# A change to a kernel

A Trainium2 kernel in raw Bass for eight cores. Each change is traced through the code before it is run; then its result is given, and at the end why.

## The inputs

From the reference program:

~~~python
kernel_name = 'mk_recurrent_d1_jaxref_2048_cbf732'
def setup_inputs(seed: int = 0):
    np.random.seed(seed)
    _w = jnp.asarray
    def _L0_attn_setup():
        import jax, jax.numpy as jnp
        import numpy as np
        D_MODEL = 2048
        NHEAD = 16
        LN_EPS = 1e-05
        key = jax.random.key(seed)
        ks = jax.random.split(key, 6)
        scale = 1.0 / np.sqrt(D_MODEL)
        return {'x': jax.random.normal(ks[0], (4, 4096, D_MODEL), dtype=jnp.float32), 'Wq': jax.random.normal(ks[1], (D_MODEL, D_MODEL), dtype=jnp.float32) * scale, 'Wv': jax.random.normal(ks[2], (D_MODEL, D_MODEL), dtype=jnp.float32) * scale, 'Wg': jax.random.normal(ks[3], (D_MODEL, D_MODEL), dtype=jnp.float32) * scale, 'Wo': jax.random.normal(ks[4], (D_MODEL, D_MODEL), dtype=jnp.float32) * scale, 'beta': jnp.full((NHEAD,), -0.2, dtype=jnp.float32), 'ln_g': jnp.ones((D_MODEL,), dtype=jnp.float32), 'ln_b': jnp.zeros((D_MODEL,), dtype=jnp.float32)}
    _L0_attn_in = _L0_attn_setup()
    def _L0_ffn_setup():
        import jax, jax.numpy as jnp
        import numpy as np
        DIM = 2048
        INNER = 4 * DIM
        EPS = 1e-05
        def simple_rms_norm(x):
            d = x.shape[-1]
            n = jnp.linalg.norm(x, axis=-1, keepdims=True)
            return x / jnp.maximum(n, 1e-12) * jnp.sqrt(jnp.asarray(d, x.dtype))
        def activation_quant(x):
            scale = 127.0 / jnp.clip(jnp.max(jnp.abs(x), axis=-1, keepdims=True), EPS)
            return jnp.clip(jnp.round(x * scale), -128, 127) / scale
        def weight_quant(w):
            scale = 1.0 / jnp.clip(jnp.mean(jnp.abs(w)), EPS)
            return jnp.clip(jnp.round(w * scale), -1, 1) / scale
        def ste(x, q):
            return x + jax.lax.stop_gradient(q - x)
        def bitlinear158(x, w):
            xn = simple_rms_norm(x)
            xq = ste(xn, activation_quant(xn))
            wq = ste(w, weight_quant(w))
            return jnp.einsum('bsi,oi->bso', xq, wq)
        key = jax.random.key(seed)
        k1, k2, k3 = jax.random.split(key, 3)
        x = jax.random.normal(k1, (4, 2048, DIM), dtype=jnp.float32)
        w1 = jax.random.normal(k2, (INNER, DIM), dtype=jnp.float32) * DIM ** (-0.5)
        w2 = jax.random.normal(k3, (DIM, INNER), dtype=jnp.float32) * INNER ** (-0.5)
        return {'x': x, 'w1': w1, 'w2': w2}
    _L0_ffn_in = _L0_ffn_setup()
    _d = {
        "L0_attn_x": _L0_attn_in["x"],
        "L0_attn_Wq": _L0_attn_in["Wq"],
        "L0_attn_Wv": _L0_attn_in["Wv"],
        "L0_attn_Wg": _L0_attn_in["Wg"],
        "L0_attn_Wo": _L0_attn_in["Wo"],
        "L0_attn_beta": _L0_attn_in["beta"],
        "L0_attn_ln_g": _L0_attn_in["ln_g"],
        "L0_attn_ln_b": _L0_attn_in["ln_b"],
        "L0_ffn_w1": _L0_ffn_in["w1"],
        "L0_ffn_w2": _L0_ffn_in["w2"],
    }
    _x0 = _d["L0_attn_x"]
    _d["L0_attn_x"] = jax.random.normal(jax.random.fold_in(jax.random.key(seed), 1), (2, 16384, 2048), dtype=_x0.dtype)
    del _x0
    return _d
~~~

## The kernel

This version passes the check below. Parts that the changes do not touch are left out, as marked.

~~~python
import numpy as np
import ml_dtypes
import concourse.bass as bass
import concourse.mybir as mybir
from concourse.bass_utils import run_bass_kernel_spmd
from contextlib import ExitStack
F32 = mybir.dt.float32
BF16 = mybir.dt.bfloat16
FP16 = mybir.dt.float16
FP8 = mybir.dt.float8e4
AF = mybir.ActivationFunctionType
ALU = mybir.AluOpType
AX = mybir.AxisListType
D = 2048
INNER = 8192
NCORE = 8
TOK = 4096
PREF = 12288
NPT = PREF // 128
LN_EPS = 1e-5
SQD = 45.254833995939045
SQI = 90.50966799187809
OFF = 1536.0
MAGIC = 12582912.0
AMIN = 1e-5 * 1e-12 * LN_EPS ** 0.5 / SQD
TWO25, TWO50 = 2.0 ** 25, 2.0 ** 50
Q, GV, GG, GO = 0, 1, 2, 3
NRING = 5
NPF = 11
# ... lines 30 to 32 left out
ORDER = (P1, P2, P6, P5, P7, P4, P3)
SLOT = {P1: 0, P2: 1, P3: 2, P6: 3, P5: 4, P7: 5, P4: 6}
STAGES = ((0, Q), (0, GG), (0, GV), (0, GO), (1, Q), (1, GV), (1, GG), (1, GO))
ABS1 = {(0, GV): 40, (1, Q): 24}
QUANT1 = {(1, Q): 16, (1, GV): 10, (1, GG): 8, (1, GO): 30}
ABS2 = {(1, GV): 16, (1, GG): 16}
NABS2F, DQ = 32, 16
class Tally:
    def __init__(self, sem, table):
        self.sem, self.n, self.table = sem, 0, table
    def up(self, *name, k=1):
        self.n += k
        if name:
            self.table[name] = self.n
        return k
    def mark(self, *name):
        self.table[name] = self.n
    def at(self, *name):
        return self.table.get(name, 1)
def share(total, s, steps=64):
    return range(total * s // steps, total * (s + 1) // steps)
def base_of(table, stage):
    return sum(table.get(k, 0) for k in STAGES[:STAGES.index(stage)])
# ... lines 56 to 66 left out
def q0_steps():
    return [(c, n) for n in range(4) for c in range(4)] + [(c, n) for c in range(4, 16) for n in range(4)]
def steps(hf, st):
    if hf == 0 and st == Q:
        return q0_steps()
    if hf == 0 and st == GV:
        return [(c, 2 * hp + n) for hp in range(2) for c in range(16) for n in range(2)]
    return [(c, n) for c in range(16) for n in range(4)]
def pieces():
    out = []
    for hf, st in STAGES:
        out += [(hf, st, q) for q in range(32 if (hf, st) == (0, GV) else 16)]
    return out
PIECES = pieces()
RING = {p: r for r, p in enumerate(PIECES)}
def piece_at(hf, st, s):
    return RING[hf, st, s // 2 if (hf, st) == (0, GV) else s // 4]
def out_order(hf):
    if hf == 0:
        first = [(o, t) for t8 in (0, 8) for o in (0, 1) for t in range(t8, t8 + 8, 2)]
        return first + [(o, t) for o in (2, 3) for t in range(0, 16, 2)]
    return [(o, t) for o in range(4) for t in range(0, 16, 2)]
def turn_pair(j):
    return 10 + j * 18 // 15
def weight_slots():
    slot, before, held, nxt = [], [], {}, 0
    for r, (hf, st, q) in enumerate(PIECES):
# ... lines 94 to 104 left out
def pair_tiles(g):
    tb, p = divmod(g, 4)
    return 8 * tb + p, 8 * tb + 4 + p
def build():
    tables = {}
    _program(bass.Bass("TRN2", target_bir_lowering=False), tables)
    nc = bass.Bass("TRN2", target_bir_lowering=False)
    _program(nc, tables)
    return nc
def _program(nc, tables):
    def dt(name, shape, dtyp, kind):
        return nc.dram_tensor(name, shape, dtyp, kind=kind).ap()
# ... lines 117 to 134 left out
    with ExitStack() as ctx:
        base = (nc.sbuf_base + 63) // 64 * 64
        spot = [0]
        def at(name, width, dtyp, off):
            return nc.alloc_sbuf_tensor_at(name, [128, width], dtyp, offset=base + off)
        OX, OY, ORING, OZ, OP, OBG, OWP, OSM = 0, 65536, 131072, 151552, 167936, 176128, 192512, 205824
# ... lines 141 to 170 left out
        T1 = [at(f"T1_{p}", 2048, FP16, 14336 * p) for p in range(4)]
        T2 = [at(f"T2_{p}", 2048, FP16, 14336 * p + 4096) for p in range(4)]
        S1 = [at(f"S1_{p}", 1024, FP16, 14336 * p + 8192) for p in range(4)]
        S2 = [at(f"S2_{p}", 1024, FP16, 14336 * p + 10240) for p in range(4)]
        S4 = [at(f"S4_{p}", 1024, FP16, 14336 * p + 12288) for p in range(4)]
        spots = ([57344, 61440] + [OZ + 4096 * i for i in (2, 3, 0, 1)] + [OY + 4096 * i for i in range(5)] + [OP, OP + 4096])
        wf = [at(f"wf{i}", 4096, FP8, spots[i]) for i in range(NW1)]
        u = [at(f"u{i}", 2048, F32, 86016 + 8192 * i) for i in range(4)]
        m1s = [at(f"m1s{i}", 512, F32, 118784 + 2048 * i) for i in range(2)]
        u3s = [at(f"u3s{i}", 512, F32, 122880 + 2048 * i) for i in range(2)]
        u2s = [at(f"u2s{i}", 512, F32, 126976 + 2048 * i) for i in range(4)]
        h = [at(f"h{i}", 2048, BF16, 135168 + 4096 * i) for i in range(3)]
        hsq = at("hsq", 1024, BF16, 147456)
        HM = at("HM", 256, F32, 149504)
        HS = at("HS", 256, F32, 150528)
        R1 = [at(f"R1_{p}", 8192, FP16, 57344 * p) for p in range(2)]
        R2 = [at(f"R2_{p}", 8192, FP16, 57344 * p + 16384) for p in range(2)]
        V1 = [at(f"V1_{p}", 4096, FP16, 57344 * p + 32768) for p in range(2)]
        V2 = [at(f"V2_{p}", 4096, FP16, 57344 * p + 40960) for p in range(2)]
        V4 = [at(f"V4_{p}", 4096, FP16, 57344 * p + 49152) for p in range(2)]
        hs = [at(f"hs{i}", 4096, BF16, 114688 + 8192 * i) for i in range(3)]
        hq = [at(f"hq{i}", 4096, FP16, 114688 + 8192 * i) for i in range(3)]
        wg = [at(f"wg{i}", 4096, FP8, 139264 + 4096 * i) for i in range(NW2)]
        n1s = [at(f"n1s{i}", 512, F32, 172032 + 2048 * i) for i in range(2)]
        n2s = [at(f"n2s{i}", 512, F32, 176128 + 2048 * i) for i in range(2)]
        cb = [at(f"cb{i}", 512, F32, 180224 + 2048 * i) for i in range(8)]
        xres = [at(f"xres{i}", 512, F32, 196608 + 2048 * i) for i in range(3)]
        sin = [at(f"sin{i}", 512, BF16, 202752 + 1024 * i) for i in range(3)]
        def small(name, width, dtyp=F32):
            size = {F32: 4, BF16: 2, FP16: 2}[dtyp]
            t = at(name, width, dtyp, OSM + spot[0])
            spot[0] += (width * size + 31) // 32 * 32
            return t
        idb = small("idb", 128, BF16)
        idh = small("idh", 128, FP16)
        ones = small("ones", 128)
        iota = small("iota", 1)
        onb = small("onb", 128, BF16)
        beta = small("beta", 16)
        lng = small("lng", 16)
        lnb = small("lnb", 16)
        lam = small("lam", 16)
        lnl = small("lnl", 16)
        expb = small("expb", 16)
        carry = small("carry", 16)
        zT = small("zT", 256, BF16)
        absw = small("absw", 128)
        RS = small("RS", 32)
        AM = small("AM", 32)
        VX = small("VX", 32)
        E1 = small("E1", 32)
        AH = small("AH", 32)
        E2 = small("E2", 32)
        fh = small("fh", 96)
        bst = small("bst", 24)
        mv = [small(f"mv{i}", 2) for i in range(2)]
        lx = small("lx", 1)
        aq = small("aq", 2)
        pst = small("pst", 24)
        pmv = [small(f"pmv{i}", 8) for i in range(2)]
        psx = [small(f"psx{i}", 2) for i in range(2)]
        prs = [small(f"prs{i}", 8) for i in range(2)]
        E4 = small("E4", 64)
        L4 = small("L4", 64)
        BASE = [small(f"BASE{i}", 64, BF16) for i in range(2)]
        zsum = small("zsum", 8)
        cons = small("cons", 2)
        wcol = small("wcol", 8)
        assert OSM + spot[0] <= 212800, spot[0]
        ps = [ctx.enter_context(nc.psum_tensor(f"ps{i}", [128, 512], F32)) for i in range(8)]
        psb = [t.bitcast(BF16) for t in ps]
        psh = [t.bitcast(FP16) for t in ps]
        def tally(name):
            return Tally(ctx.enter_context(nc.semaphore(name)), tables.setdefault(name, {}))
        T = tally("t_done")
        V = tally("v_done")
        S = tally("s_done")
        G = tally("g_done")
        CL = tally("consts_loaded")
        XS = [[tally(f"x_loaded{k}_{i}") for i in range(len(xs[k]))] for k in range(2)]
        XQ = [[tally(f"xq_stored{k}_{i}") for i in range(2)] for k in range(2)]
        PF = [tally(f"pref_loaded{i}") for i in range(NPF)]
        BG = [tally(f"bg_loaded{i}") for i in range(2)]
        BF = [tally(f"bg_loaded_f{i}") for i in range(2)]
        RG = [tally(f"ring_loaded{i}") for i in range(NRING + 8)]
        QS = [tally(f"quant_stored{i}") for i in range(2)]
        GS = [tally(f"gate_stored{i}") for i in range(2)]
        GL = [tally(f"gate_loaded{i}") for i in range(8)]
        SS = [tally(f"s_stored{i}") for i in range(4)]
        TL = [tally(f"pair_loaded{i}") for i in range(8)]
        WF = [tally(f"w1_loaded{i}") for i in range(NW1)]
        HD = [tally(f"h_stored{i}") for i in range(3)]
        HL = [tally(f"h_loaded{i}") for i in range(3)]
        WG = [tally(f"w2_loaded{i}") for i in range(NW2)]
        XR = [tally(f"res_loaded{i}") for i in range(3)]
        SI = [tally(f"s_loaded{i}") for i in range(3)]
        OS = [tally(f"out_stored{i}") for i in range(8)]
        OB = ((0, 1), (2, 3), (4, 5), (6, 7))
        XB = ((2, 4), (4, 6))
        def xn_at(c, n):
            return xn[:, 2048 * c + 512 * n:2048 * c + 512 * n + 512]
        def y_at(c, n):
            return y[:, 2048 * c + 512 * n:2048 * c + 512 * n + 512]
        def tok(t, n):
            return t[:, 512 * n:512 * n + 512]
        def col(t, i):
            return t[:, i:i + 1]
        def of(lists, i):
            k = i // 16
            return lists[k][(i - 16 * k) % len(lists[k])]
        def lag(lists, i):
            k = i // 16
            return i - len(lists[k]) if i - 16 * k >= len(lists[k]) else None
        tasks = {}
        order_bg = []
        for hf, st in STAGES:
            for s in range(64):
                for t in weight_tasks(hf, st, s):
                    tasks.setdefault((hf, st, s), []).append((len(order_bg),) + t)
                    order_bg.append(t)
        for d in range(64):
            for t in ([("a", 96 + u) for u in share(NABS2F, d, DQ)] if d < DQ
                      else [("q", 64 + u) for u in share(64, d - DQ, 64 - DQ)]):
                tasks.setdefault(("f1", d), []).append((len(order_bg),) + t)
                order_bg.append(t)
        g_half1 = min(t[0][0] for k, t in tasks.items() if k[0] == 1)
        def bg_loaded(g):
            return (BG if g < tasks[("f1", 0)][0][0] else BF)[g % 2]
        def bg_free(b, g):
            if g >= 2:
                if order_bg[g - 2][0] == "a":
                    b.wait_ge(S.sem, S.at("bg", g - 2))
                else:
                    b.wait_ge(V.sem, V.at("bg", g - 2))
        def units_of(piece):
            return [(QS[j % 2], QS[j % 2].at("u", j)) for j in (8 * piece + 6, 8 * piece + 7)]
        def sync(b):
            def load_x(i):
                k, before = i // 16, lag(xs, i)
                if before is not None:
                    b.wait_ge(V.sem, V.at("xqm", before))
                    b.wait_ge(S.sem, S.at("xnm", before))
                elif k == 1:
                    b.wait_ge(V.sem, V.at("yg", 0, 63))
                t = of(XS, i)
                b.dma_start(out=of(xs, i)[:, :], in_=x_d[128 * i:128 * i + 128, :]).then_inc(t.sem, t.up("x", i, k=16))
            def store_xq(i):
                b.wait_ge(S.sem, S.at("xqe", i, 1))
                t = of(XQ, i)
                b.dma_start(out=xq_d[i], in_=of(xqT, i)[:, :]).then_inc(t.sem, t.up("xq", i, k=16))
            def load_bg(g, unit):
                bg_free(b, g)
                if g < 2:
                    b.wait_ge(T.sem, T.at("pz", NPT // 4 - 1))
                elif g in (g_half1, g_half1 + 1):
                    b.wait_ge(T.sem, T.at("mm", 0, GO, 63))
                b.dma_start(out=bg[g % 2][:, :], in_=w12_d[unit]).then_inc(bg_loaded(g).sem, bg_loaded(g).up("bg", g, k=16))
            def load_pair(g):
                tb, p = divmod(g, 4)
                for k, i in enumerate(pair_tiles(g)):
                    if tb > 0:
                        b.wait_ge(T.sem, T.at("pfree", g - 4))
                    elif k == 0:
                        b.wait_ge(T.sem, T.at("mm", 1, GG, 63))
                    t = of(XQ, i)
                    b.wait_ge(t.sem, t.at("xq", i))
                    dst = (T1, T2)[k][p]
                    b.dma_start(out=dst[:, :], in_=xq_d[i]).then_inc(TL[2 * p + k].sem, TL[2 * p + k].up("t", g, k=16))
            for i in range(3):
                load_x(i)
            for i in range(16):
                if i + 3 < 16:
                    load_x(i + 3)
                store_xq(i)
            for s in range(1, 64, 2):
                k = s // 2 % 2
                b.wait_ge(S.sem, S.at("ev", 0, GG, s))
                b.dma_start(out=g_d[s // 4, :, 1024 * (s // 2 % 2):1024 * (s // 2 % 2) + 1024], in_=gst[k][:, :]
                            ).then_inc(GS[k].sem, GS[k].up("g", s, k=16))
            def load_gate(q):
                c, n = q % 16, q // 16
                if q >= 8:
                    b.wait_ge(V.sem, V.at("yg", 0, q - 8))
                if q == 0:
                    b.wait_ge(T.sem, T.at("pz", NPT // 4 - 1))
                    b.wait_ge(T.sem, T.at("ztr"))
                    for k in range(2):
                        b.wait_ge(GS[k].sem, GS[k].at("g", 61 + 2 * k))
                b.dma_start(out=gl[q % 8][:, :], in_=g_d[c, :, 512 * n:512 * n + 512]
                            ).then_inc(GL[q % 8].sem, GL[q % 8].up("g", q, k=16))
            for hf, st in STAGES:
                for s in range(64):
                    if (hf, st, s) == (1, GO, 8):
                        for g in range(4):
                            load_pair(g)
                    for g, kind, unit in tasks.get((hf, st, s), ()):
                        load_bg(g, unit)
                    if (hf, st) == (0, GV) and s >= 32:
                        load_gate(s - 32)
                if (hf, st) == (0, GV):
                    for q in range(32, 64):
                        load_gate(q)
                    load_x(16)
                    load_x(17)
                    for i in range(16, 32):
                        if i + 2 < 32:
                            load_x(i + 2)
                        store_xq(i)
            def load_w1(w):
                ic, k = (w // 7) % 8, w % 7
                if w >= NW1:
                    b.wait_ge(T.sem, T.at("wfree", w - NW1))
                elif w >= 11:
                    for i in range(4):
                        b.wait_ge(SS[i].sem, SS[i].at("s", 1, 60 + i))
                elif w >= 4:
                    b.wait_ge(T.sem, T.at("mm", 1, GO, 63))
                elif w >= 2:
                    b.wait_ge(T.sem, T.at("blk", RING[1, GO, 8]))
                if w < 56:
                    for t, v in units_of(ic):
                        b.wait_ge(t.sem, v)
                b.dma_start(out=wf[w % NW1][:, :], in_=wq1_d[ic, SLOT[ORDER[k]]]
                            ).then_inc(WF[w % NW1].sem, WF[w % NW1].up("w", w, k=16))
            nw = 0
            for chunk in range(32):
                tb, ic = divmod(chunk, 8)
                while nw < 7 * chunk + 7:
                    if tb > 0 and ic == 0 and nw == 7 * chunk + 6:
                        load_pair(4 * tb)
                        load_pair(4 * tb + 1)
                    load_w1(nw)
                    nw += 1
                if tb > 0 and ic == 0:
                    load_pair(4 * tb + 2)
                    load_pair(4 * tb + 3)
            for j in (126, 127):
                b.wait_ge(QS[j % 2].sem, QS[j % 2].at("u", j))
            def load_h(g):
                blk, q = divmod(g, 8)
                k, pr, half = q // 4, (q // 2) % 2, q % 2
                t = pair_tiles(2 * blk + pr)[k]
                if g >= 3:
                    b.wait_ge(T.sem, T.at("ht", 4 * (g - 3) + 3))
                else:
                    b.wait_ge(V.sem, V.at("hmx", 63, 1, 1))
                    b.wait_ge(S.sem, S.at("sq", 63, 1, 1))
                if g == 2:
                    b.wait_ge(HD[0].sem, HD[0].at("h", 63, 0))
                if q == 0:
                    d = min(63, 16 * ((2 * blk + 1) // 4) + 15)
                    for dd in (d - 1, d):
                        for pp in range(2):
                            i = (2 * dd + pp) % 3
                            b.wait_ge(HD[i].sem, HD[i].at("h", dd, pp))
                b.dma_start(out=hs[g % 3][:, :], in_=h_d[128 * t:128 * t + 128, 4096 * half:4096 * half + 4096]
                            ).then_inc(HL[g % 3].sem, HL[g % 3].up("h", g, k=16))
            def piece_of(tc):
                blk, jj = divmod(tc, 32)
                if jj >= 24:
                    return 56 * blk + (jj - 24) // 2
                return 56 * (blk - 1) + 28 + (8 + jj // 2 if jj < 16 else 24 + (jj - 16) // 2)
            for g in range(3):
                load_h(g)
            follow = {}
            for g in range(11, 64):
                follow.setdefault(piece_of(4 * (g - 3) + 3) + NW2, []).append(g)
            for v in range(8 * 56):
                if v == NW2:
                    for g in range(3, 11):
                        load_h(g)
                if v >= NW2:
                    b.wait_ge(T.sem, T.at("vfree", v - NW2))
                else:
                    b.wait_ge(S.sem, S.at("sq", 63, 1, 1))
                    b.wait_ge(V.sem, V.at("hmx", 63, 1, 1))
                    b.wait_ge(T.sem, T.at(P3, 63, 1))
                    if v == 2:
                        b.wait_ge(V.sem, V.at("hn2"))
                op, k, kp = (v // 28) % 2, (v // 4) % 7, v % 4
                b.dma_start(out=wg[v % NW2][:, :], in_=wq2_d[op, SLOT[ORDER[k]], kp]
                            ).then_inc(WG[v % NW2].sem, WG[v % NW2].up("w", v, k=16))
                for g in follow.get(v, ()):
                    load_h(g)
            for q in range(8):
                b.wait_ge(OS[q].sem, OS[q].at("o", 120 + q))
        def pool(b):
            def load_w(r):
                hf, st, piece = PIECES[r]
                if wprev[r] is not None:
                    b.wait_ge(T.sem, T.at("blk", wprev[r]))
                elif r >= NRING and hf == 0:
                    b.wait_ge(S.sem, S.at("abs", 39))
                elif r >= NRING:
                    b.wait_ge(V.sem, V.at("yg", 1, 63))
                b.dma_start(out=wr[wslot[r]][:, :], in_=W_d[st][piece % 16]
                            ).then_inc(RG[wslot[r]].sem, RG[wslot[r]].up("w", r, k=16))
            def load_pref(i):
                if i >= NPF:
                    b.wait_ge(T.sem, T.at("pt", i - NPF))
                b.dma_start(out=pf[i % NPF][:, :], in_=xp_d[PREF - 128 * i - 128:PREF - 128 * i, :]
                            ).then_inc(PF[i % NPF].sem, PF[i % NPF].up("p", i, k=16))
            def store_unit(j):
                b.wait_ge(V.sem, V.at("unit", j))
                if j < 64:
                    ic, kt = divmod(j, 8)
                    dst = wq1_d[ic, :, :, 512 * kt:512 * kt + 512]
                else:
                    op, kt = divmod(j - 64, 32)
                    dst = wq2_d[op, :, kt // 8, :, 512 * (kt % 8):512 * (kt % 8) + 512]
                b.dma_start(out=dst.rearrange("s p f -> p s f"), in_=wst[j % 2][:, :].rearrange("p (s f) -> p s f", s=7)
                            ).then_inc(QS[j % 2].sem, QS[j % 2].up("u", j, k=16))
            def store_units(hf, st, s):
                for g, kind, unit in tasks.get((hf, st, s), ()):
                    if kind == "q":
                        store_unit(unit)
            def subtract_mean(q):
                c, n = q % 16, q // 16
                b.wait_ge(V.sem, V.at("ymean", 0, n))
                if q >= 2:
                    b.wait_ge(V.sem, V.at("nrm2", 0, q - 2))
                b.wait_ge(V.sem, V.at("yb", 0, c, n))
                b.tensor_tensor(nrm0[q % 2][:, :], y_at(c, n), tok(sumy, n), ALU.subtract).then_inc(G.sem, G.up("nrm1", 0, q))
            for r in range(NRING):
                load_w(r)
            for i in range(NPF):
                load_pref(i)
            nxt = NRING
            for blk in range(32):
                if blk >= 5:
                    for i in range(4 * (blk - 5) + NPF, min(NPT, 4 * (blk - 5) + NPF + 4)):
                        load_pref(i)
                load_w(nxt)
                nxt += 1
            for hf, st in STAGES[2:]:
                for s, (c, n) in enumerate(steps(hf, st)):
                    r_now = piece_at(hf, st, s)
                    if (hf, st) == (0, GV) and s >= 37:
                        subtract_mean(s - 37)
                    if st == GV and c > 0:
                        b.wait_ge(S.sem, S.at("ysq", hf, s))
                        b.wait_ge(G.sem, G.n)
                        b.tensor_tensor(tok(sumq, n), tok(sumq, n), sqt[s % 2][:, :], ALU.add
                                        ).then_inc(G.sem, G.up("sumq", hf, s))
                    if st != GO:
                        limit = r_now + NRING if s % (2 if (hf, st) == (0, GV) else 4) == 0 else 0
                    else:
                        limit = RING[hf, GO, 0] + {0: 9, 15 + 8 * (hf == 0): 13, 31: 16, 47: 19}.get(s, 0)
                    while nxt < min(len(PIECES), limit):
                        load_w(nxt)
                        nxt += 1
                    if hf == 1 and s > 0:
                        store_units(hf, st, s - 1)
                if (hf, st) == (0, GV):
                    for q in range(27, 64):
                        if q == 30:
                            while nxt < RING[0, GO, 9]:
                                load_w(nxt)
                                nxt += 1
                        subtract_mean(q)
                if hf == 1:
                    store_units(hf, st, 63)
            def load_bg(g, unit):
                bg_free(b, g)
                b.dma_start(out=bg[g % 2][:, :], in_=w12_d[unit]).then_inc(bg_loaded(g).sem, bg_loaded(g).up("bg", g, k=16))
            def store_h(d, pr):
                tb, ic, p = d // 16, (d // 2) % 8, 2 * (d % 2) + pr
                i = (2 * d + pr) % 3
                b.wait_ge(S.sem, S.at("h", d, pr, 1))
                for k, t in enumerate(pair_tiles(4 * tb + p)):
                    dst = h_d[128 * t:128 * t + 128, :].rearrange("p (a f) -> p a f", a=2)[:, :, 512 * ic:512 * ic + 512]
                    b.dma_start(out=dst, in_=h[i][:, 1024 * k:1024 * k + 1024].rearrange("p (a f) -> p a f", a=2)
                                ).then_inc(HD[i].sem, HD[i].up("h", d, pr, k=16))
            for d in range(64):
                for g, kind, unit in tasks[("f1", d)]:
                    load_bg(g, unit)
                if d > 0:
                    store_h(d - 1, 0)
                    store_h(d - 1, 1)
                    for g, kind, unit in tasks[("f1", d - 1)]:
                        if kind == "q":
                            store_unit(unit)
            store_h(63, 0)
            store_h(63, 1)
            for g, kind, unit in tasks[("f1", 63)]:
                store_unit(unit)
            def ask(f):
                t, c0 = fin_place(f)
                i = f % 3
                if f >= 3:
                    b.wait_ge(V.sem, V.at("out", f - 3))
                else:
                    for j in (126, 127):
                        b.wait_ge(QS[j % 2].sem, QS[j % 2].at("u", j))
                for k in range(4):
                    b.wait_ge(SS[k].sem, SS[k].n)
                b.dma_start(out=xres[i][:, :], in_=x_d[128 * t:128 * t + 128, c0:c0 + 512]
                            ).then_inc(XR[i].sem, XR[i].up("x", f, k=16))
                b.dma_start(out=sin[i][:, :], in_=s_d[128 * t:128 * t + 128, c0:c0 + 512]
                            ).then_inc(SI[i].sem, SI[i].up("s", f, k=16))
            for f in range(3):
                ask(f)
            for f in range(128):
                t, c0 = fin_place(f)
                q = f % 8
                b.wait_ge(V.sem, V.at("out", f))
                if f + 3 < 128:
                    ask(f + 3)
                b.dma_start(out=out_d[128 * t:128 * t + 128, c0:c0 + 512], in_=cb[q][:, :]
                            ).then_inc(OS[q].sem, OS[q].up("o", f, k=16))
        def fin_place(f):
            seg, q = divmod(f, 8)
            blk, op = divmod(seg, 2)
            which, pr = divmod(q, 2)
            tiles = pair_tiles(2 * blk + pr)
            second, right = ((0, 0), (1, 1), (1, 0), (0, 1))[which]
            return tiles[second], 1024 * right + 512 * op
        def make_sums(b, own):
            def sums(g):
                p = g % 4
                if g >= 4:
                    b.wait_ge(T.sem, T.at("pfree", g - 4))
                for k in range(2):
                    b.wait_ge(TL[2 * p + k].sem, TL[2 * p + k].at("t", g))
                b.tensor_tensor(S1[p][:, :], T2[p][:, 0:1024], T2[p][:, 1024:2048], ALU.add).then_inc(V.sem, V.up("S1", g))
                own()
                b.tensor_tensor(S2[p][:, :], S1[p][:, :], T1[p][:, 0:1024], ALU.subtract).then_inc(V.sem, V.up("S2", g))
                b.tensor_tensor(T2[p][:, 0:1024], T1[p][:, 0:1024], T2[p][:, 0:1024], ALU.subtract).then_inc(V.sem, V.up("S3", g))
                own()
                b.tensor_tensor(S4[p][:, :], T1[p][:, 1024:2048], S2[p][:, :], ALU.subtract).then_inc(V.sem, V.up("S4", g))
            return sums
        def vector(b):
            def own():
                b.wait_ge(V.sem, V.n)
            sums = make_sums(b, own)
            b.memset(ones[:, :], 1.0).then_inc(V.sem, V.up())
            b.memset(cons[:, 0:1], LN_EPS).then_inc(V.sem, V.up())
            b.memset(cons[:, 1:2], MAGIC).then_inc(V.sem, V.up("init"))
            def x_tile(i):
                x, m = of(xs, i), mv[i % 2]
                t = of(XS, i)
                b.wait_ge(t.sem, t.at("x", i))
                own()
                for k in range(4):
                    b.bn_stats(bst[:, 6 * k:6 * k + 6], x[:, 512 * k:512 * k + 512]).then_inc(V.sem, V.up())
                if i >= 2:
                    b.wait_ge(S.sem, S.at("xrs", i - 2))
                own()
                b.bn_aggr(m[:, 0:2], bst[:, :]).then_inc(V.sem, V.up("xvar", i))
                own()
                b.tensor_scalar(x[:, :], x[:, :], m[:, 0:1], None, ALU.subtract).then_inc(V.sem, V.up("xc", i))
                b.tensor_copy(col(VX, i), m[:, 1:2]).then_inc(V.sem, V.up())
                own()
                b.reduce_max(col(AM, i), x[:, :], AX.X, apply_absolute_value=True).then_inc(V.sem, V.up())
                own()
                b.tensor_scalar(aq[:, 0:1], col(AM, i), AMIN, 1.0 / 127.0, ALU.max, ALU.mult).then_inc(V.sem, V.up())
                own()
                b.reciprocal(aq[:, 1:2], aq[:, 0:1]).then_inc(V.sem, V.up())
                before = lag(xqm, i)
                if before is not None:
                    b.wait_ge(T.sem, T.at("xqt", before, 1))
                own()
                b.tensor_scalar(of(xqm, i)[:, :], x[:, :], aq[:, 1:2], OFF, ALU.mult, ALU.add).then_inc(V.sem, V.up("xqm", i))
            def x_scales():
                n2, nr = fh[:, 0:32], fh[:, 32:64]
                own()
                b.tensor_scalar(n2, VX[:, :], LN_EPS, None, ALU.add).then_inc(V.sem, V.up())
                own()
                b.reciprocal(n2, n2).then_inc(V.sem, V.up())
                own()
                b.scalar_tensor_tensor(n2, VX[:, :], float(D), n2, ALU.mult, ALU.mult).then_inc(V.sem, V.up())
                own()
                b.tensor_scalar(n2, n2, 1e-34, None, ALU.max).then_inc(V.sem, V.up("xn2"))
                b.wait_ge(S.sem, S.at("xnrm"))
                b.reciprocal(E1[:, :], nr).then_inc(V.sem, V.up())
                own()
                b.scalar_tensor_tensor(E1[:, :], n2, 0.5, E1[:, :], ALU.mult, ALU.mult).then_inc(V.sem, V.up())
                own()
                b.scalar_tensor_tensor(nr, nr, 0.5, E1[:, :], ALU.mult, ALU.add).then_inc(V.sem, V.up())
                own()
                b.tensor_scalar(nr, nr, 1e-12, None, ALU.max).then_inc(V.sem, V.up())
                own()
                b.reciprocal(nr, nr).then_inc(V.sem, V.up())
                b.tensor_tensor(E1[:, :], AM[:, :], RS[:, :], ALU.mult).then_inc(V.sem, V.up())
                own()
                b.scalar_tensor_tensor(E1[:, :], nr, SQD, E1[:, :], ALU.mult, ALU.mult).then_inc(V.sem, V.up())
                own()
                b.tensor_scalar(E1[:, :], E1[:, :], 1e-5, 1.0 / 127.0, ALU.max, ALU.mult).then_inc(V.sem, V.up())
            def pref_group(g):
                p = g % 2
                if g >= 2:
                    b.wait_ge(S.sem, S.at("prs", g - 2))
                for jj in range(3):
                    i = 4 * g + jj
                    b.wait_ge(PF[i % NPF].sem, PF[i % NPF].at("p", i))
                    own()
                    for k in range(4):
                        b.bn_stats(pst[:, 6 * k:6 * k + 6], pf[i % NPF][:, 512 * k:512 * k + 512]).then_inc(V.sem, V.up())
                    own()
                    b.bn_aggr(pmv[p][:, 2 * jj:2 * jj + 2], pst[:, :]).then_inc(V.sem, V.up())
                b.wait_ge(S.sem, S.at("psum", g))
                b.tensor_scalar(pmv[p][:, 6:7], psx[p][:, 0:1], -1.0, None, ALU.mult).then_inc(V.sem, V.up())
                own()
                b.scalar_tensor_tensor(pmv[p][:, 7:8], pmv[p][:, 6:7], psx[p][:, 0:1], psx[p][:, 1:2], ALU.mult, ALU.add
                                       ).then_inc(V.sem, V.up("pvar", g))
                if g >= 2:
                    b.wait_ge(T.sem, T.at("pz", g - 2))
                b.wait_ge(S.sem, S.at("prs", g))
                for jj in range(4):
                    b.tensor_scalar(BASE[p][:, 16 * jj:16 * jj + 16], E4[:, 16 * jj:16 * jj + 16], prs[p][:, 4 + jj:5 + jj],
                                    None, ALU.mult).then_inc(V.sem, V.up("base", g))
                own()
                b.tensor_tensor(E4[:, :], E4[:, :], L4[:, :], ALU.mult).then_inc(V.sem, V.up())
            for i in range(3):
                x_tile(i)
            b.wait_ge(CL.sem, CL.at("all"))
            b.wait_ge(S.sem, S.at("lnl"))
            b.tensor_scalar(lnl[:, :], lnl[:, :], -1e4, None, ALU.max).then_inc(V.sem, V.up())
            own()
            b.tensor_scalar(expb[:, :], lnl[:, :], iota[:, 0:1], None, ALU.mult).then_inc(V.sem, V.up())
            for jj in range(4):
                own()
                b.scalar_tensor_tensor(E4[:, 16 * jj:16 * jj + 16], lnl[:, :], float(128 * jj), expb[:, :], ALU.mult, ALU.add
                                       ).then_inc(V.sem, V.up("e4"))
            for i in range(3, 16):
                x_tile(i)
            b.wait_ge(S.sem, S.at("l4"))
            for g in range(24):
                pref_group(g)
            b.wait_ge(T.sem, T.at("pz", 23))
            for k in range(4):
                own()
                b.reduce_sum(zsum[0:16, k:k + 1], ps[4 + k][0:16, :], AX.X).then_inc(V.sem, V.up())
            own()
            b.reduce_sum(zsum[0:16, 4:5], zsum[0:16, 0:4], AX.X).then_inc(V.sem, V.up())
            own()
            b.tensor_scalar(zsum[0:16, 4:5], zsum[0:16, 4:5], 1.0 / D, None, ALU.mult).then_inc(V.sem, V.up())
            own()
            for k in range(4):
                b.tensor_scalar(zb[0:16, 512 * k:512 * k + 512], ps[4 + k][0:16, :], zsum[0:16, 4:5], None, ALU.subtract
                                ).then_inc(V.sem, V.up("zb"))
            b.wait_ge(T.sem, T.at("ztr"))
            b.tensor_copy(zT[:, :], ps[7][:, 0:256]).then_inc(V.sem, V.up("zT"))
            def unit(g, j):
                w = wst[j % 2]
# ... lines 716 to 738 left out
            def units(key):
                for g, kind, j in tasks.get(key, ()):
                    if kind == "q":
                        unit(g, j)
            def weight_mean(k):
                b.wait_ge(S.sem, S.at("abs", 64 * k + 63))
                own()
                b.reduce_sum(wcol[:, k:k + 1], absw[:, 64 * k:64 * k + 64], AX.X).then_inc(V.sem, V.up("wtot", k))
                b.wait_ge(T.sem, T.at("wtot", k))
                own()
                b.tensor_scalar(wcol[:, 2 + k:3 + k], ps[6 + k][:, 0:1], 1.0 / (INNER * D), 1e-5, ALU.mult, ALU.max
                                ).then_inc(V.sem, V.up())
                own()
                b.reciprocal(wcol[:, 4 + k:5 + k], wcol[:, 2 + k:3 + k]).then_inc(V.sem, V.up("wmean", k))
            def mean_of(hf, n):
                b.wait_ge(T.sem, T.at("ysum", hf, n))
                if n == 0 or (hf == 0 and n == 2):
                    own()
                b.tensor_scalar(tok(sumy, n), ps[4 + n][:, :], 1.0 / D, None, ALU.mult).then_inc(V.sem, V.up("ymean", hf, n))
            def var_of(hf, n):
                b.wait_ge(T.sem, T.at("ymsq", hf, n))
                own()
                b.tensor_tensor(tok(sumq, n), tok(sumy, n), tok(sumy, n), ALU.mult).then_inc(V.sem, V.up())
                own()
                b.scalar_tensor_tensor(tok(sumq, n), ps[4 + n][:, :], 1.0 / D, tok(sumq, n),
                                       ALU.mult, ALU.subtract).then_inc(V.sem, V.up())
                own()
                b.tensor_scalar(tok(sumq, n), tok(sumq, n), 0.0, None, ALU.max).then_inc(V.sem, V.up("yvar", hf, n))
            def scan(hf, s, c, n):
                b.wait_ge(T.sem, T.at("mm", hf, GV, s))
                b.wait_ge(S.sem, S.at("ev", hf, GG if hf == 0 else Q, 63))
                if hf == 1 and s < 2:
                    for i in range(4):
                        b.wait_ge(SS[i].sem, SS[i].at("s", 0, 60 + i))
                first = n == 0 or (hf == 0 and n == 2)
                own()
                b.tensor_tensor_scan(St[s % 2][:, :], lam[:, c:c + 1].broadcast_to([128, 512]), ps[s % 4][:, :],
# ... lines 776 to 779 left out
                V.mark("yb", hf, c, n)
                if n == 3 or (hf == 0 and n == 1):
                    b.tensor_copy(carry[:, c:c + 1], St[s % 2][:, 511:512]).then_inc(V.sem, V.up())
            def gated0(q):
# ... lines 784 to 793 left out
                if c == 15:
                    V.mark("ygn", 0, n)
            blocks = iter(range(64))
            for s, (c, n) in enumerate(steps(0, GV)):
                if n == 0:
                    b.wait_ge(T.sem, T.at("carry", c))
# ... lines 800 to 808 left out
                elif s >= 38 and (s - 38) % 4 < 3:
                    gated0(next(blocks))
            mean_of(0, 2)
            mean_of(0, 3)
            for q in blocks:
                if q == 32:
                    var_of(0, 2)
# ... lines 816 to 823 left out
            for s in range(64):
                units((1, Q, s))
            for s, (c, n) in enumerate(steps(1, GV)):
                scan(1, s, c, n)
                units((1, GV, s))
            for n in range(4):
                mean_of(1, n)
# ... lines 831 to 833 left out
            def gated(s):
                c1, n1 = divmod(s, 4)
                b.wait_ge(S.sem, S.at("ev", 1, GG, s))
                b.wait_ge(V.sem, V.at("nrm2", 1, s))
                b.scalar_tensor_tensor(y_at(c1, n1), nrmt[s % 2][:, :], lnb[:, c1:c1 + 1], gate[s % 4][:, :],
                                       ALU.add, ALU.mult).then_inc(V.sem, V.up("yg", 1, s))
                if c1 == 15:
                    V.mark("ygn", 1, n1)
# ... lines 842 to 857 left out
            def add_max(d, pr):
                tb, ic, p = d // 16, (d // 2) % 8, 2 * (d % 2) + pr
                i = (2 * d + pr) % 3
                for k, t in enumerate(pair_tiles(4 * tb + p)):
                    b.wait_ge(S.sem, S.at("h", d, pr, k))
                    b.reduce_max(col(HM, 8 * t + ic), h[i][:, 1024 * k:1024 * k + 1024], AX.X, apply_absolute_value=True
                                 ).then_inc(V.sem, V.up("hmx", d, pr, k))
            def c11(d, pr):
                if d >= 2:
                    b.wait_ge(S.sem, S.at("h", d - 2, pr, 1))
                b.wait_ge(T.sem, T.at(P2, d, pr))
                b.wait_ge(S.sem, S.at("m1s", d, pr))
                b.tensor_tensor(u[2 * (d % 2) + pr][:, 0:512], ps[6 + pr][:, :], m1s[pr][:, :], ALU.add
                                ).then_inc(V.sem, V.up("c11", d, pr))
# ... lines 872 to 931 left out
            def quantise(blk, q):
                g = 8 * blk + q
                k, pr, half = q // 4, (q // 2) % 2, q % 2
                t = pair_tiles(2 * blk + pr)[k]
                b.wait_ge(HL[g % 3].sem, HL[g % 3].at("h", g))
                b.tensor_scalar(hq[g % 3][:, :], hs[g % 3][:, :], col(AH, t), OFF, ALU.mult, ALU.add
                                ).then_inc(V.sem, V.up("hq", g))
            def turned(blk, k, jj):
                pr, kt = jj // 8, 8 * (jj % 8)
                tc = 32 * blk + 16 * k + jj
                b.wait_ge(T.sem, T.at("ht", tc))
                dst = (R1, R2)[k][pr]
                b.tensor_scalar(dst[:, 128 * kt:128 * kt + 1024], psh[6 + tc % 2][:, :], -OFF, None, ALU.add
                                ).then_inc(V.sem, V.up("he", tc))
            def sum12(blk, pr):
                own()
                b.tensor_tensor(V1[pr][:, :], R2[pr][:, 0:4096], R2[pr][:, 4096:8192], ALU.add).then_inc(V.sem, V.up("s1", blk, pr))
                own()
                b.tensor_tensor(V2[pr][:, :], V1[pr][:, :], R1[pr][:, 0:4096], ALU.subtract).then_inc(V.sem, V.up("s2", blk, pr))
            def sum34(blk, pr):
                b.wait_ge(V.sem, V.at("s2", blk, pr))
                b.tensor_tensor(R2[pr][:, 0:4096], R1[pr][:, 0:4096], R2[pr][:, 0:4096], ALU.subtract
                                ).then_inc(V.sem, V.up("s3", blk, pr))
                b.tensor_tensor(V4[pr][:, :], R1[pr][:, 4096:8192], V2[pr][:, :], ALU.subtract
                                ).then_inc(V.sem, V.up("s4", blk, pr))
            def finish(f):
                q, i = f % 8, f % 3
                b.wait_ge(S.sem, S.at("silu", f))
                b.wait_ge(SI[i].sem, SI[i].at("s", f))
                b.tensor_tensor(cb[q][:, :], cb[q][:, :], sin[i][:, :], ALU.mult).then_inc(V.sem, V.up("fm", f))
                b.wait_ge(XR[i].sem, XR[i].at("x", f))
                b.wait_ge(V.sem, V.at("fm", f))
                b.tensor_tensor(cb[q][:, :], cb[q][:, :], xres[i][:, :], ALU.add).then_inc(V.sem, V.up("out", f))
            def cb_free(q, seg):
                if seg > 0:
                    b.wait_ge(OS[q].sem, OS[q].at("o", 8 * (seg - 1) + q))
# ... lines 968 to 1019 left out
        def scalar(b):
            def own():
                b.wait_ge(S.sem, S.n)
# ... lines 1023 to 1043 left out
            def x_turned(i):
                t0 = 128 * (i % 16)
                for hb in range(2):
                    b.wait_ge(T.sem, T.at("xnt", i, hb))
                    dst = xn[:, 16384 * hb:16384 * hb + 16384].rearrange("p (c t) -> p c t", c=8)[:, :, t0:t0 + 128]
                    b.activation(dst, psb[XB[i // 16][0] + hb][:, :].rearrange("p (c t) -> p c t", c=8), AF.Copy
                                 ).then_inc(S.sem, S.up("xne", i, hb))
            def xq_turned(i):
                t = of(xqT, i)
                before = lag(xqT, i)
                if before is not None:
                    b.wait_ge(of(XQ, i).sem, of(XQ, i).at("xq", before))
                for hb in range(2):
                    b.wait_ge(T.sem, T.at("xqt", i, hb))
                    b.activation(t[:, 1024 * hb:1024 * hb + 1024], psh[XB[i // 16][1] + hb][:, :], AF.Copy, bias=-OFF
                                 ).then_inc(S.sem, S.up("xqe", i, hb))
# ... lines 1060 to 1070 left out
            def pref_rs(g):
                p = g % 2
                b.wait_ge(V.sem, V.at("pvar", g))
                if g >= 2:
                    b.wait_ge(V.sem, V.at("base", g - 2))
                b.activation(prs[p][:, 0:4], pmv[p][:, 1:8:2], AF.Ln, bias=eps).then_inc(S.sem, S.up())
                own()
                b.activation(prs[p][:, 4:8], prs[p][:, 0:4], AF.Exp, scale=-0.5).then_inc(S.sem, S.up("prs", g))
# ... lines 1079 to 1149 left out
            def square(hf, s, c, n):
                b.wait_ge(V.sem, V.at("y", hf, s))
                if s >= 2 and hf == 0 and steps(0, GV)[s - 2][0] > 0:
                    b.wait_ge(G.sem, G.at("sumq", 0, s - 2))
                elif s >= 6 and hf == 1:
# ... lines 1155 to 1163 left out
            def inverse_std(hf, lo, hi, *name):
                own()
                b.activation(sumq[:, lo:hi], sumq[:, lo:hi], AF.Ln, bias=eps).then_inc(S.sem, S.up())
                own()
                b.activation(sumq[:, lo:hi], sumq[:, lo:hi], AF.Exp, scale=-0.5).then_inc(S.sem, S.up(*name))
            for s, (c, n) in enumerate(steps(0, GV)):
                square(0, s, c, n)
                weights((0, GV, s))
                if s == 36:
                    b.wait_ge(V.sem, V.at("yvar", 0, 1))
# ... lines 1174 to 1191 left out
            for s, (c, n) in enumerate(steps(1, Q)):
                evac(1, Q, s, c, n, s % 6)
                weights((1, Q, s))
            for s, (c, n) in enumerate(steps(1, GV)):
                if s < 2:
                    for i in range(4):
                        b.wait_ge(SS[i].sem, SS[i].at("s", 0, 60 + i))
                square(1, s, c, n)
                weights((1, GV, s))
            for s, (c, n) in enumerate(steps(1, GG)):
                evac(1, GG, s, c, n, s % 4)
# ... lines 1203 to 1209 left out
            def m1(d, pr):
                b.wait_ge(T.sem, T.at(P1, d, pr))
                if d > 0:
                    b.wait_ge(V.sem, V.at("c11", d - 1, pr))
                b.activation(m1s[pr][:, :], ps[2 * (d % 2) + pr][:, :], AF.Copy).then_inc(S.sem, S.up("m1s", d, pr))
            def e1_of(d, pr, k):
                tb, p = d // 16, 2 * (d % 2) + pr
                return col(E1, pair_tiles(4 * tb + p)[k])
# ... lines 1218 to 1260 left out
            def silu(f, src):
                q = f % 8
                t, c0 = fin_place(f)
                if src is not cb[q] and f >= 8:
                    b.wait_ge(OS[q].sem, OS[q].at("o", f - 8))
                b.activation(cb[q][:, :], src[:, :], AF.Silu, scale=col(E2, t)).then_inc(S.sem, S.up("silu", f))
            def turned(blk, k, jj):
                pr, kt = jj // 8, 8 * (jj % 8)
                tc = 32 * blk + 16 * k + jj
                b.wait_ge(T.sem, T.at("ht", tc))
                dst = (R1, R2)[k][pr]
                b.activation(dst[:, 128 * kt:128 * kt + 1024], psh[6 + tc % 2][:, :], AF.Copy, bias=-OFF
                             ).then_inc(S.sem, S.up("he", tc))
# ... lines 1274 to 1313 left out
        def tensor(b):
# ... lines 1315 to 1351 left out
            def project(hf, st, s, c, n, bank):
# ... lines 1353 to 1359 left out
                mm.then_inc(T.sem, T.up("mm", hf, st, s))
                if n == 3 or (hf == 0 and st == GV and n == 1):
                    T.mark("blk", r)
            def sum_y(hf, s):
                c, n = steps(hf, GV)[s]
                b.wait_ge(V.sem, V.at("y", hf, s))
                b.matmul(ps[4 + n][:, :], onb[:, :], y_at(c, n), start=(c == 0), stop=(c == 15), skip_group_check=True
                         ).then_inc(T.sem, T.up("ysum", hf, n))
            def sum_squares(hf, n):
                b.wait_ge(V.sem, V.at("ymean", hf, n))
                b.wait_ge(G.sem, G.at("sumq", hf, {0: {0: 30, 1: 31, 2: 62, 3: 63}, 1: {0: 60, 1: 61, 2: 62, 3: 63}}[hf][n]))
                b.matmul(ps[4 + n][:, :], ones[:, :], tok(sumq, n), start=True, stop=True).then_inc(T.sem, T.up("ymsq", hf, n))
# ... lines 1372 to 1403 left out
            b.wait_ge(V.sem, V.at("zT"))
            for s, (c, n) in enumerate(steps(0, GV)):
                r = piece_at(0, GV, s)
                if s >= 4:
                    b.wait_ge(V.sem, V.at("scan", 0, s - 4))
                else:
                    b.wait_ge(S.sem, S.at("ev", 0, GG, 60 + s))
                if n == 0:
# ... lines 1412 to 1417 left out
                    mm.then_inc(T.sem, T.up("carry", c))
                project(0, GV, s, c, n, s % 4)
                if s >= 3:
                    sum_y(0, s - 3)
# ... lines 1422 to 1426 left out
            def output_pair(hf, P):
# ... lines 1428 to 1434 left out
                else:
                    b.wait_ge(S.sem, S.at("ev", 1, GG, 63))
                if o == 0 or (hf == 0 and P < 16):
                    b.wait_ge(V.sem, V.at("ygn", hf, t0 // 4))
                for dg in range(4):
# ... lines 1440 to 1465 left out
            for s, (c, n) in enumerate(steps(1, Q)):
# ... lines 1467 to 1472 left out
                if s == 36:
                    b.wait_ge(S.sem, S.at("xqe", 31, 1))
                    b.wait_ge(V.sem, V.at("wtot", 0))
                    b.matmul(ps[6][:, 0:1], ones[:, :], wcol[:, 0:1], start=True, stop=True
                             ).then_inc(T.sem, T.up("wtot", 0))
            for s, (c, n) in enumerate(steps(1, GV)):
                if s >= 4:
                    b.wait_ge(V.sem, V.at("scan", 1, s - 4))
                else:
                    b.wait_ge(S.sem, S.at("ev", 1, Q, 60 + s))
                project(1, GV, s, c, n, s % 4)
                if s >= 6:
                    sum_y(1, s - 6)
# ... lines 1486 to 1499 left out
            def operand(k, p, kt):
                t, k0 = {P1: (T1, 0), P2: (T1, 1024), P6: (S2, 0), P5: (S1, 0), P7: (T2, 0), P4: (T2, 1024), P3: (S4, 0)}[k]
                return t[p][:, k0 + 128 * kt:k0 + 128 * kt + 128]
# ... lines 1503 to 1581 left out
            def operand2(k, pr, kt):
                t, k0 = {P1: (R1, 0), P2: (R1, 4096), P6: (V2, 0), P5: (V1, 0), P7: (R2, 0), P4: (R2, 4096), P3: (V4, 0)}[k]
                return t[pr][:, k0 + 128 * kt:k0 + 128 * kt + 128]
# ... lines 1585 to 1641 left out
            def _(b):
                sync(b)
            @block.gpsimd
            def _(b):
                pool(b)
            @block.vector
            def _(b):
                vector(b)
            @block.scalar
            def _(b):
                scalar(b)
            @block.tensor
            def _(b):
                tensor(b)
def _blocks(W):
    K, M = W.shape
    return np.ascontiguousarray(W.reshape(K // 128, 128, M // 128, 128).transpose(2, 1, 0, 3).reshape(M // 128, 128, K))
def _units(WT):
    K, M = WT.shape
    a = WT.reshape(2, K // 256, 128, 2, M // 1024, 512)
    a = np.stack([a[0, :, :, 1], a[0, :, :, 0], a[1, :, :, 0], a[1, :, :, 1]], axis=0)
    return np.ascontiguousarray(a.transpose(3, 1, 2, 0, 4).reshape((M // 1024) * (K // 256), 128, 2048))
# ... lines 1664 to 1686 left out
def kernel(**inputs):
    nc = build()
    in_maps = make_in_maps(inputs)
    res = run_bass_kernel_spmd(nc, in_maps, core_ids=list(range(NCORE)))
    out = np.empty((2, 16384, D), dtype=np.float32)
    for k in range(NCORE):
        o = np.asarray(res.results[k]["out"])
        out[k // 4, TOK * (k % 4):TOK * (k % 4) + TOK] = o
    return out
~~~

## The check

Each version is built for the chip and then run in the instruction-level simulator with its race detector on. The run must end, and the outputs must be finite and agree with the reference within bounds. A version can fail by a data race, a semaphore race, a deadlock, NaN or inf, wrong values, a read of memory that it has not written, or a refusal by the build. The simulator fills memory that was never written with NaN and refuses most reads of bytes that still belong to an earlier tile.

## Change 1, to the kernel above

~~~diff
--- before.py
+++ after.py
@@ -358,6 +358,7 @@
                         b.wait_ge(GS[k].sem, GS[k].at("g", 61 + 2 * k))
                 b.dma_start(out=gl[q % 8][:, :], in_=g_d[c, :, 512 * n:512 * n + 512]
                             ).then_inc(GL[q % 8].sem, GL[q % 8].up("g", q, k=16))
+            blocks = iter(range(64))
             for hf, st in STAGES:
                 for s in range(64):
                     if (hf, st, s) == (1, GO, 8):
@@ -365,10 +366,10 @@
                             load_pair(g)
                     for g, kind, unit in tasks.get((hf, st, s), ()):
                         load_bg(g, unit)
-                    if (hf, st) == (0, GV) and s >= 32:
-                        load_gate(s - 32)
+                    if (hf, st) == (0, GV) and (32 <= s < 40 or s >= 40 and s % 4 < 3):
+                        load_gate(next(blocks))
                 if (hf, st) == (0, GV):
-                    for q in range(32, 64):
+                    for q in blocks:
                         load_gate(q)
                     load_x(16)
                     load_x(17)
@@ -502,11 +503,12 @@
                         load_pref(i)
                 load_w(nxt)
                 nxt += 1
+            blocks = iter(range(64))
             for hf, st in STAGES[2:]:
                 for s, (c, n) in enumerate(steps(hf, st)):
                     r_now = piece_at(hf, st, s)
-                    if (hf, st) == (0, GV) and s >= 37:
-                        subtract_mean(s - 37)
+                    if (hf, st) == (0, GV) and s >= 37 and (s - 37) % 4 < 3:
+                        subtract_mean(next(blocks))
                     if st == GV and c > 0:
                         b.wait_ge(S.sem, S.at("ysq", hf, s))
                         b.wait_ge(G.sem, G.n)
@@ -522,7 +524,7 @@
                     if hf == 1 and s > 0:
                         store_units(hf, st, s - 1)
                 if (hf, st) == (0, GV):
-                    for q in range(27, 64):
+                    for q in blocks:
                         if q == 30:
                             while nxt < RING[0, GO, 9]:
                                 load_w(nxt)
~~~

### Trace

1. The hunks, in order.
- Hunk 1 (sync): adds a local iterator `blocks` over 0..63 before the stage loop.
- Hunk 2 (sync): `load_gate` inside (0, GV) runs at s = 32..39 and then on three steps in four; the tail loop runs over what remains. Touches `gl[0..7]`, semaphores `GL`, waits on V "yg".
- Hunk 3 (pool): a second local `blocks`.
- Hunk 3 (pool), too: `subtract_mean` runs from s = 37 on three steps in four. Touches `nrm0[0..1]`, `y`, `sumy`, semaphore G.
- Hunk 4 (pool): the tail loop runs over the rest; its `q == 30` branch stays.

2. Names. Each `blocks` is local to `sync` or `pool`; vector has its own `blocks = iter(range(64))`. No printed nested helper in sync or pool reads the name. `for q in blocks` exhausts it within (0, GV), and the later stages fail the `(hf, st) == (0, GV)` test before `next` could run. `_program` runs twice and builds new iterators each time.

3. Counts in sync. s = 32..39 gives q = 0..7. From 40 to 63 there are six groups of four with three loads each: 18 loads, q = 8..25. The tail does q = 26..63. Every q comes once, in rising order, so `GL[q % 8].up("g", q, k=16)` gives the same values as before: q = 0 gives 16, q = 8 gives 32, q = 56 gives 128.

4. Counts in pool. s - 37 runs 0..26: six full groups give 18, then 24, 25, 26 give three more, so q = 0..20 in the loop and 21..63 after it. The value q = 30 is still met in the tail, so `while nxt < RING[0, GO, 9]` still runs, after the same subtractions 0..28 and 29 as before. All 64 blocks are produced.

5. Does the slower load overwrite a gate slot or leave it unfilled? `load_gate(q)` keeps `b.wait_ge(V.sem, V.at("yg", 0, q - 8))` for q >= 8, so slot q % 8 is reused only after its former reader. The q = 0 waits on "pz", "ztr" and both `GS` stay with q = 0, still the first load. At most one load per slot is in flight, as load q needs yg(q - 8), the consumer of the load before it. `gated0` is partly left out, so its read wait is not seen, but the `GL` values under its names are the same.

6. Can sync now stall vector? Vector runs `gated0` at s >= 38 with (s - 38) % 4 < 3: q = 0 at 38, 1 at 39, 2 at 40, 3 at 42, 8 at 48, 18 at 62, 19 at 63. Sync's new places: q = 8 at 40, 9 at 41, 10 at 42, 11 at 44, 18 at 53, 25 at 62. Load 8 needs yg(0), vector step 38; load 11 at 44 needs yg(3), step 42; load 25 at 62 needs yg(17), vector step 60 (17 = 5·3 + 2, so 38 + 20 + 2). Each load needs a vector step two earlier and is consumed eight or more steps later. The old q = 26 at s = 58 needed yg(18), vector step 62, so the old code waited further ahead.

7. Does the shift make a cycle through `load_bg`? At each step sync issues `load_bg` first, with `bg_free` waiting on S "bg" g - 2, a scalar task no later than that step. Scalar at step s waits for V "y" of s and G "sumq" s - 2. A late scalar task at s may need a load behind sync's gate at s - 1, which needs vector's gated0 of step about s - 3. That one needs `nrm1`, taken in step 8. Loads needed by vector at step v stand at sync steps v - 8 or earlier (q = 0..7: 0 at 32 for vector 38, 7 at 39 for vector 47). So the gate loads never wait on a later step through this path.

8. Pool against vector. Pool places: q = 0, 1, 2 at 37, 38, 39; 3, 4, 5 at 41, 42, 43; 6 at 45; 18, 19, 20 at 61, 62, 63. Vector's gated0(q) stands one step later for each q < 20: 38, 39, 40, 42, ..., 62, 63. Block 20 comes after vector's loop and pool's step 63 issues it. The subtraction at pool step s comes before that step's "ysq" wait, so it depends only on ysq(s - 1) and older.
In the reverse direction q waits for nrm2(q - 2): q = 2 at pool 39 needs gated0(0), vector 38; q = 3 at 41 needs vector 39; q = 5 at 43 needs vector 42; q = 20 at 63 needs gated0(18), vector 62. Every such wait points to an earlier step, and gated0(q - 2) itself needs pool's q - 2, already issued.

9. The combined chain: scalar tasks at s, sync's gate at s - 1, vector at s - 3, pool at s - 4, ysq(s - 5), scalar at s - 5. It descends strictly. The start rests on scalar's s == 36 wait for "yvar" 0, 1 and on vector lines left out, which are unchanged; tensor's `sum_squares` needs sumq 30 and 31 for n = 0 and 1, both before pool reaches 37.

10. Is there a stall at pool's skipped steps, or through `load_w`? At s = 40 pool goes straight to `b.wait_ge(S.sem, S.at("ysq", hf, s))` and `b.wait_ge(G.sem, G.n)`, the form already used at s < 37. The two sumq adds at n and n' are therefore fully ordered. `load_w` keeps its place and limit r_now + 5; pool waits there on vector steps no later than before. In the tail the possible "abs" 39 wait at q = 30 needs scalar's GV tasks, whose `load_bg` at sync step 63 now follows gate 25 and yg(17); earlier it followed gate 30 and yg(22), from after vector's loop.

11. G values. "nrm1" and "sumq" share semaphore G, and their order changes. Both tables come from `G.up` in the issue order of the same code, so `G.at("sumq", 0, s - 2)` and the nrm1 values follow the new order. Only gpsimd increments G. Could a later nrm1 finish before the preceding sumq and satisfy its count? The Trainium skill's account of GpSimd gives each Q7 strict FIFO and says an instruction completes once all eight cores are done; with core-wise in-order work a later one cannot complete first. The sumq-then-nrm1 adjacency is an elementwise pair on the same partitions of each core, and the next sumq waits for `G.n`.

12. Data. `nrm0[q % 2]` is rewritten after nrm2(q - 2). Its inputs keep "ymean" and "yb"; q = 16 and on has n = 1, whose ymean and yb come from the first GV half. For q >= 32, n = 2 needs mean_of(0, 2), which vector issues before block 20. `y` is still overwritten only by the same block's later gated0. Vector's var_of(0, 2) at q = 32 needs sumq 62, issued in pool's loop.

13. Later users. `load_x(16)` and `load_x(17)` follow all 64 gates and hold their own `yg` 0, 63 wait, so the later gate loads cannot run into xs. `load_bg` ordering rests on its own waits, not on the gate waits now removed from in front of it; for g >= 2 that is `bg_free`.

14. Weighing. No printed access loses its wait, all sequences stay complete, and every cross-engine wait points backwards. The riskiest access is the DMA into `gl[q % 8]` at its new place, closed by `V.at("yg", 0, q - 8)`; the tightest timing is nrm1 one step before gated0, closed by its place ahead of the same step's ysq wait. The change matches pool and sync to vector's existing three-in-four pattern. The forecast is a pass, with a small remainder for the left-out lines.

Verdict before the run: it passes the check (chance of passing: 94 in 100).

### Result

The version passed the check. It also gave the right result on a Trainium2 chip.

## Why change 1 passed

A near version deadlocked:

~~~text
DeadlockException: Deadlock detected!
simulate(): machine quiescent with 5 timeline(s) still parked — deadlock:
  Core 0: SP waits for DVE, DVE waits for PL, PL waits for ACT, ACT waits for SP.
  Core 0: SP is stuck at I-513 (EventSemaphore, just before kernel.py:359): v_done (Sem101) is 941 and must be >= 943. DVE I-7568 (TensorScalarPtr, kernel.py:788) would add 1, but comes 2 instructions after I-7566, where DVE is stuck; 3158 more instructions would add to it.
[cut]
~~~

From that version to this one:

~~~diff
--- before.py
+++ after.py
@@ -359,4 +359,5 @@
                 b.dma_start(out=gl[q % 8][:, :], in_=g_d[c, :, 512 * n:512 * n + 512]
                             ).then_inc(GL[q % 8].sem, GL[q % 8].up("g", q, k=16))
+            blocks = iter(range(64))
             for hf, st in STAGES:
                 for s in range(64):
@@ -366,8 +367,8 @@
                     for g, kind, unit in tasks.get((hf, st, s), ()):
                         load_bg(g, unit)
-                    if (hf, st) == (0, GV) and s >= 32:
-                        load_gate(s - 32)
+                    if (hf, st) == (0, GV) and (32 <= s < 40 or s >= 40 and s % 4 < 3):
+                        load_gate(next(blocks))
                 if (hf, st) == (0, GV):
-                    for q in range(32, 64):
+                    for q in blocks:
                         load_gate(q)
                     load_x(16)
~~~

The riskiest place is the wait at the top of `load_gate`, `b.wait_ge(V.sem, V.at("yg", 0, q - 8))`. SP is one in-order queue, so this wait also delays every later `load_bg`, and scalar's `weights` need those loads.

The line that keeps it right is `if (hf, st) == (0, GV) and (32 <= s < 40 or s >= 40 and s % 4 < 3):` with `load_gate(next(blocks))`. Every load from 8 to 25 then waits on a `gated0` placed two vector steps earlier: load 8 at 40 on block 0 at 38, load 25 at 62 on block 17 at 60.

The near version differs only in keeping `load_gate(s - 32)`, one load per step. Load 26 then stands at 58 and needs block 18, at vector step 62. That needs pool's `subtract_mean(18)` at 61, behind the wait for "ysq" of 60, and scalar reaches its square of 60 only after `weights` of 59, whose `load_bg` stands behind the blocked gate. This is the message's cycle: SP waits for DVE, DVE for PL, PL for ACT, ACT for SP, with `v_done` at 941 short of 943. The message does not name the load; the step counts point to 26, but only as likely, since `weight_tasks`, which sets the steps that have a `load_bg`, is left out.

In the original kernel pool issued block 18 at 55, behind "ysq" of 54 only.

The rule comes from the code and the message.

The trace in hindsight. The forecast was right, by the real cause. Step 6 decided it (each load two vector steps behind), and step 9 closed the chain: scalar at s, gate at s - 1, vector s - 3, pool s - 4, "ysq" s - 5.

One false statement, step 7: "Loads needed by vector at step v stand at sync steps v - 8 or earlier". Recounted, loads 0 to 2 lead by 6 and loads 3 to 5 by 7; from 6 on it is at least 8. The conclusion stands.

Steps 5, 8 and 12 lean on `gated0`, whose body is partly left out; step 9 leans on unprinted vector lines; step 10's "abs" wait is a possibility, since `weight_slots` is cut. The pass settles the doubt about a cycle. The chip's right result agrees.

To carry over. When producers or consumers on several in-order queues are re-paced, lay out every queue's step for each block and check that each wait points to an earlier step, following the chain through unrelated loads queued behind a blocked wait.
